# Two-phase raw-Bass post-LN layer: per-token head attention with rotary embedding, then a gated FFN, both software-pipelined with split float32r matmuls

A Trainium2 kernel in raw Bass, reviewed for correctness before it was run.

## The reference

~~~python
import numpy as np
import jax
import jax.numpy as jnp
def _softmax(x, axis=-1):
    return jax.nn.softmax(x, axis=axis)
def _gelu(x):
    return jax.nn.gelu(x, approximate=True)
def _silu(x):
    return jax.nn.silu(x)
def _sigmoid(x):
    return jax.nn.sigmoid(x)
def _layernorm(x, axis=-1, eps=1e-05):
    m = jnp.mean(x, axis=axis, keepdims=True)
    v = jnp.var(x, axis=axis, keepdims=True)
    return (x - m) / jnp.sqrt(v + eps)
def _scatter_add(tgt, idx, src, axis=0):
    return tgt.at[idx].add(src)
def _segment_sum(src, seg, n):
    return jax.ops.segment_sum(src, seg, n)
kernel_name = 'mk_seq_postln_d1_jaxref_r4_3ed2c7'
def setup_inputs(seed: int=0):
    np.random.seed(seed)
    _w = jnp.asarray
    def _L0_attn_setup():
        import jax, jax.numpy as jnp
        import numpy as np
        N_EMBD = 512
        N_HEADS = 16
        HEAD_DIM = N_EMBD // N_HEADS
        THETA = 10000.0
        def _rope_tables(seq_len, head_dim):
            inv = 1.0 / THETA ** (jnp.arange(0, head_dim, 2, dtype=jnp.float32) / head_dim)
            pos = jnp.arange(seq_len, dtype=jnp.float32)
            freqs = jnp.outer(pos, inv)
            return (jnp.cos(freqs)[None, :, None, :], jnp.sin(freqs)[None, :, None, :])
        def _apply_rope(t, cos, sin):
            B, S, H, D = t.shape
            tr = t.reshape(B, S, H, D // 2, 2)
            x0, x1 = (tr[..., 0], tr[..., 1])
            r0 = x0 * cos - x1 * sin
            r1 = x0 * sin + x1 * cos
            return jnp.stack([r0, r1], axis=-1).reshape(B, S, H, D)
        key = jax.random.key(seed)
        ks = jax.random.split(key, 9)
        B, S, E = (4, 512, N_EMBD)
        scale = 1.0 / np.sqrt(E)
        inp = {'x': jax.random.normal(ks[0], (B, S, E), dtype=jnp.float32), 'Wq': jax.random.normal(ks[1], (E, E), dtype=jnp.float32) * scale, 'bq': jnp.zeros((E,), dtype=jnp.float32), 'Wk': jax.random.normal(ks[2], (E, E), dtype=jnp.float32) * scale, 'bk': jnp.zeros((E,), dtype=jnp.float32), 'Wv': jax.random.normal(ks[3], (E, E), dtype=jnp.float32) * scale, 'bv': jnp.zeros((E,), dtype=jnp.float32), 'Wo': jax.random.normal(ks[4], (E, E), dtype=jnp.float32) * scale, 'bo': jnp.zeros((E,), dtype=jnp.float32)}
        return inp
    _L0_attn_in = _L0_attn_setup()
    def _L0_ffn_setup():
        import jax, jax.numpy as jnp
        import numpy as np
        HIDDEN = 512
        INTER = 1408
        B, S = (2, 512)
        def _ternary(key, shape):
            return jax.random.randint(key, shape, -1, 2).astype(jnp.float32)
        key = jax.random.key(seed)
        ks = jax.random.split(key, 7)
        x = jax.random.normal(ks[0], (B, S, HIDDEN), dtype=jnp.float32)
        gate_w = _ternary(ks[1], (INTER, HIDDEN))
        up_w = _ternary(ks[2], (INTER, HIDDEN))
        down_w = _ternary(ks[3], (HIDDEN, INTER))
        gate_s = jax.random.uniform(ks[4], (INTER,), minval=0.01, maxval=0.1, dtype=jnp.float32)
        up_s = jax.random.uniform(ks[5], (INTER,), minval=0.01, maxval=0.1, dtype=jnp.float32)
        down_s = jax.random.uniform(ks[6], (HIDDEN,), minval=0.01, maxval=0.1, dtype=jnp.float32)
        return {'x': x, 'gate_w': gate_w, 'up_w': up_w, 'down_w': down_w, 'gate_s': gate_s, 'up_s': up_s, 'down_s': down_s}
    _L0_ffn_in = _L0_ffn_setup()
    _d = {'L0_attn_x': _L0_attn_in['x'], 'L0_attn_Wq': _L0_attn_in['Wq'], 'L0_attn_bq': _L0_attn_in['bq'], 'L0_attn_Wk': _L0_attn_in['Wk'], 'L0_attn_bk': _L0_attn_in['bk'], 'L0_attn_Wv': _L0_attn_in['Wv'], 'L0_attn_bv': _L0_attn_in['bv'], 'L0_attn_Wo': _L0_attn_in['Wo'], 'L0_attn_bo': _L0_attn_in['bo'], 'L0_ffn_gate_w': _L0_ffn_in['gate_w'], 'L0_ffn_up_w': _L0_ffn_in['up_w'], 'L0_ffn_down_w': _L0_ffn_in['down_w'], 'L0_ffn_gate_s': _L0_ffn_in['gate_s'], 'L0_ffn_up_s': _L0_ffn_in['up_s'], 'L0_ffn_down_s': _L0_ffn_in['down_s']}
    _x0 = _d['L0_attn_x']
    _d['L0_attn_x'] = jax.random.normal(jax.random.fold_in(jax.random.key(seed), 1), (8, 1024, 512), dtype=_x0.dtype)
    del _x0
    return _d
def reference(L0_attn_x, L0_attn_Wq, L0_attn_bq, L0_attn_Wk, L0_attn_bk, L0_attn_Wv, L0_attn_bv, L0_attn_Wo, L0_attn_bo, L0_ffn_gate_w, L0_ffn_up_w, L0_ffn_down_w, L0_ffn_gate_s, L0_ffn_up_s, L0_ffn_down_s):
    def _L0_attn_ref(x, Wq, bq, Wk, bk, Wv, bv, Wo, bo):
        import jax, jax.numpy as jnp
        import numpy as np
        N_EMBD = 512
        N_HEADS = 16
        HEAD_DIM = N_EMBD // N_HEADS
        THETA = 10000.0
        def _rope_tables(seq_len, head_dim):
            inv = 1.0 / THETA ** (jnp.arange(0, head_dim, 2, dtype=jnp.float32) / head_dim)
            pos = jnp.arange(seq_len, dtype=jnp.float32)
            freqs = jnp.outer(pos, inv)
            return (jnp.cos(freqs)[None, :, None, :], jnp.sin(freqs)[None, :, None, :])
        def _apply_rope(t, cos, sin):
            B, S, H, D = t.shape
            tr = t.reshape(B, S, H, D // 2, 2)
            x0, x1 = (tr[..., 0], tr[..., 1])
            r0 = x0 * cos - x1 * sin
            r1 = x0 * sin + x1 * cos
            return jnp.stack([r0, r1], axis=-1).reshape(B, S, H, D)
        B, S, E = x.shape
        H, D = (N_HEADS, HEAD_DIM)
        q = (x @ Wq.T + bq).reshape(B, S, H, D)
        k = (x @ Wk.T + bk).reshape(B, S, H, D)
        v = (x @ Wv.T + bv).reshape(B, S, H, D)
        cos, sin = _rope_tables(S, D)
        q = _apply_rope(q, cos, sin)
        k = _apply_rope(k, cos, sin)
        qk = jnp.einsum('bshd,bstd->bsht', q, k) / jnp.sqrt(jnp.float32(D))
        att = jax.nn.softmax(qk, axis=-1)
        out = jnp.einsum('bsht,bstd->bshd', att, v)
        out = jnp.swapaxes(out, 1, 2).reshape(B, S, E)
        return out @ Wo.T + bo
    def _L0_ffn_ref(x, gate_w, up_w, down_w, gate_s, up_s, down_s):
        import jax, jax.numpy as jnp
        import numpy as np
        HIDDEN = 512
        INTER = 1408
        B, S = (2, 512)
        def _ternary(key, shape):
            return jax.random.randint(key, shape, -1, 2).astype(jnp.float32)
        b, s, h = x.shape
        xf = x.reshape(b * s, h)
        g = jnp.einsum('th,ih->ti', xf, gate_w) * gate_s
        u = jnp.einsum('th,ih->ti', xf, up_w) * up_s
        hdn = jax.nn.silu(g) * u
        out = jnp.einsum('ti,hi->th', hdn, down_w) * down_s
        return out.reshape(b, s, -1)
    x = L0_attn_x
    x = _layernorm(x + _L0_attn_ref(x, L0_attn_Wq, L0_attn_bq, L0_attn_Wk, L0_attn_bk, L0_attn_Wv, L0_attn_bv, L0_attn_Wo, L0_attn_bo), axis=-1)
    x = _layernorm(x + _L0_ffn_ref(x, L0_ffn_gate_w, L0_ffn_up_w, L0_ffn_down_w, L0_ffn_gate_s, L0_ffn_up_s, L0_ffn_down_s), axis=-1)
    return x
_drawn_inputs = setup_inputs
def setup_inputs(seed=0):
    import zlib
    import numpy as np
    out = dict(_drawn_inputs(seed))
    spreads = {'L0_attn_bq': (0.0, 0.1),
     'L0_attn_bk': (0.0, 0.1),
     'L0_attn_bv': (0.0, 0.1),
     'L0_attn_bo': (0.0, 0.1)}
    factors = {}
    for name, (base, spread) in spreads.items():
        noise = np.random.default_rng([zlib.crc32(name.encode()), seed]).standard_normal(out[name].shape)
        drawn = base * np.exp(spread * noise) if base else spread * noise
        out[name] = jnp.asarray(drawn.astype(out[name].dtype))
    for name, factor in factors.items():
        out[name] = (out[name] * factor).astype(out[name].dtype)
    return out
~~~

## The kernel

A first version; none has passed the check yet.

The kernel runs a whole post-layernorm block as two hand-synchronised Bass programs. Phase one handles 64 tiles of 128 tokens: QKV projection, rotary, 16×16 attention among the heads of each token by block-masked matmuls, output projection and the first layernorm. It also splits the FFN weights into float32r high and low parts in DRAM. Phase two keeps those split weights resident and streams blocks of 512 rows through gate/up, SiLU, down projection and the second layernorm. Large products are computed as hi·hi + hi·lo + lo·hi for near-fp32 accuracy, and five engine programs overlap through fixed step lags.

~~~python
from contextlib import ExitStack
import concourse.bass as bass
from concourse import mybir
ALU = mybir.AluOpType
ACT = mybir.ActivationFunctionType
AX = mybir.AxisListType
F32 = mybir.dt.float32
F32R = mybir.dt.float32r
P = 128
E = 512
H = 16
D = E // H
KE = E // P
C = 4
B4 = 4
A8 = 8
I = B4 * A8
INTER = 1408
NJ = INTER // P
CHUNK = 2 * KE * P + E
FFN = NJ * CHUNK
EPS = 1e-5
SCALE = float(D) ** -0.5
def at_least(eng, sem, count):
    if isinstance(count, int) and count <= 0:
        return
    eng.wait_ge(sem, count)
def steps(eng, step, peel, total, tail):
    for n in range(peel):
        step(n // 2, n % 2)
    with eng.Fori(peel // 2, total // 2) as i:
        for u in range(2):
            step(i, u)
    for n in range(total, total + tail):
        step(n // 2, n % 2)
def tile_of(i, u, lag, count):
    m, half, par = 2 * i + (u - lag), i + (u - lag) // 2, (u - lag) % 2
    if isinstance(m, int) and not 0 <= m < count:
        return None
    return m, half, par
def attention_phase(nc, x_cols, x_rows, rope, w_qkvo, biases, ffn_w, eye, head_mask, x1, ffn_hi, ffn_lo):
    TILES = x_cols.shape[0]
    LAGS = 8
    SLABS = TILES // 2
    SLAB = FFN // SLABS
    assert SLAB * SLABS == FFN
    with ExitStack() as ctx:
        def sb(name, shape, dt=F32):
            return ctx.enter_context(nc.sbuf_tensor(name, shape, dt))
        def bank(name):
            return ctx.enter_context(nc.psum_tensor(name, [P, E], F32))
        def sem(name):
            return ctx.enter_context(nc.semaphore(name))
        w_raw = sb("w_raw", [P, 2, KE, E])
        w_hi = sb("w_hi", [P, 4, KE, E], F32R)
        w_lo = sb("w_lo", [P, 4, KE, E], F32R)
        bias = sb("bias", [P, 4, E])
        ident = sb("ident", [P, P])
        own_token = sb("own_token", [P, A8])
        xc = sb("xc", [P, 2, KE, P])
        xc_hi = sb("xc_hi", [P, 2, KE, P], F32R)
        xc_lo = sb("xc_lo", [P, 2, KE, P], F32R)
        rot = sb("rot", [P, 2, 2, D])
        qk_in = sb("qk_in", [P, 2, E])
        qk_cos = sb("qk_cos", [P, 2, E])
        qk_sin = sb("qk_sin", [P, 2, E])
        qk_rot = sb("qk_rot", [P, 2, E])
        v_in = sb("v_in", [P, E])
        qT = sb("qT", [P, 2, I, H])
        kX = sb("kX", [P, 2, I, C, H])
        vT = sb("vT", [P, 2, B4, H, A8])
        v8 = sb("v8", [P, 2, B4, P])
        prob = sb("prob", [P, 2, A8 * C, H])
        top = sb("top", [P, A8 * C])
        total = sb("total", [P, A8 * C])
        over = sb("over", [P, A8 * C])
        probN = sb("probN", [P, C, H, A8])
        probX = sb("probX", [P, C * B4, H, A8])
        aT_hi = sb("aT_hi", [P, 2, B4, P], F32R)
        aT_lo = sb("aT_lo", [P, 2, B4, P], F32R)
        res = sb("res", [P, 2, E])
        res_bo = sb("res_bo", [P, 2, E])
        y = sb("y", [P, 2, E])
        stats = sb("stats", [P, 6])
        mean_var = sb("mean_var", [P, 2, 2])
        rstd = sb("rstd", [P, 2])
        power = sb("power", [P, 1])
        x1_out = sb("x1_out", [P, 2, E])
        f_raw = sb("f_raw", [P, SLAB])
        f_hi = sb("f_hi", [P, SLAB], F32R)
        f_lo = sb("f_lo", [P, SLAB], F32R)
        ps_qkv = [bank("ps_q"), bank("ps_k"), bank("ps_v")]
        ps_s, ps_p, ps_vt, ps_a, ps_o = bank("ps_s"), bank("ps_p"), bank("ps_vt"), bank("ps_a"), bank("ps_o")
        w_loaded = [sem(f"w_loaded{w}") for w in range(4)]
        w_hi_done, w_lo_done = sem("w_hi_done"), sem("w_lo_done")
        const_loaded = sem("const_loaded")
        kX_zeroed, power_set, idle_cleared = sem("kX_zeroed"), sem("power_set"), sem("idle_cleared")
        xc_loaded = [sem(f"xc_loaded{u}") for u in range(2)]
        rot_loaded = [sem(f"rot_loaded{u}") for u in range(2)]
        res_loaded = [sem(f"res_loaded{u}") for u in range(2)]
        x1_stored = [sem(f"x1_stored{u}") for u in range(2)]
        f_loaded, f_hi_done, f_lo_done = sem("f_loaded"), sem("f_hi_done"), sem("f_lo_done")
        f_hi_stored, f_lo_stored = sem("f_hi_stored"), sem("f_lo_stored")
        xhi_done, xlo_done = sem("xhi_done"), sem("xlo_done")
        proj_done = [sem(f"proj_done_{w}") for w in "qkv"]
        biased = [sem(f"biased_{w}") for w in "qkv"]
        cos_done = [sem(f"cos_done_{w}") for w in "qk"]
        sin_done = [sem(f"sin_done_{w}") for w in "qk"]
        rotated = [sem(f"rotated_{w}") for w in "qk"]
        turned = [sem(f"turned_{w}") for w in "qkv"]
        scores_done, max_done, sub_done, exp_done = sem("scores_done"), sem("max_done"), sem("sub_done"), sem("exp_done")
        sum_done, over_done, prob_done = sem("sum_done"), sem("over_done"), sem("prob_done")
        probT_done, spread_done, vt_done, v8_done = sem("probT_done"), sem("spread_done"), sem("vt_done"), sem("v8_done")
        av_done, ahi_done, alo_done, o_done = sem("av_done"), sem("ahi_done"), sem("alo_done"), sem("o_done")
        res_added, y_done, stats_done, aggr_done = sem("res_added"), sem("y_done"), sem("stats_done"), sem("aggr_done")
        rstd_ready, x1_done = sem("rstd_ready"), sem("x1_done")
        block = ctx.enter_context(nc.Block())
        @block.sync
        def _(sp):
            for w in range(4):
                if w >= 2:
                    sp.wait_ge(w_hi_done, w - 1)
                    sp.wait_ge(w_lo_done, w - 1)
                sp.dma_start(w_raw[:, w % 2], w_qkvo[w]).then_inc(w_loaded[w], 16)
                if w == 1:
                    for k in range(4):
                        sp.dma_start(bias[:, k], biases[k:k + 1, :].to_broadcast([P, E])).then_inc(const_loaded, 16)
                    sp.dma_start(ident[:, :], eye).then_inc(const_loaded, 16)
                    sp.dma_start(own_token[:, :], head_mask).then_inc(const_loaded, 16)
            def step(i, u):
                if t := tile_of(i, u, 0, TILES):
                    n, half, par = t
                    at_least(sp, xhi_done, n - 1)
                    at_least(sp, xlo_done, n - 1)
                    sp.dma_start(xc[:, par], x_cols[n]).then_inc(xc_loaded[par], 16)
                    at_least(sp, rotated[1], n - 1)
                    sp.dma_start(rot[:, par], rope[n % rope.shape[0]]).then_inc(rot_loaded[par], 16)
                if t := tile_of(i, u, 3, TILES):
                    n, half, par = t
                    at_least(sp, res_added, n - 1)
                    sp.dma_start(res[:, par], x_rows[n]).then_inc(res_loaded[par], 16)
                if u == 0 and (t := tile_of(i, u, 2, TILES)):
                    slab = t[1]
                    at_least(sp, f_hi_done, slab)
                    at_least(sp, f_lo_done, slab)
                    sp.dma_start(f_raw[:, :], ffn_w[slab]).then_inc(f_loaded, 16)
                if u == 0 and (t := tile_of(i, u, 4, TILES)):
                    slab = t[1]
                    sp.wait_ge(f_hi_done, slab + 1)
                    sp.dma_start(ffn_hi[slab], f_hi[:, :].bitcast(F32)).then_inc(f_hi_stored, 16)
                    sp.wait_ge(f_lo_done, slab + 1)
                    sp.dma_start(ffn_lo[slab], f_lo[:, :].bitcast(F32)).then_inc(f_lo_stored, 16)
                if t := tile_of(i, u, 7, TILES):
                    n, half, par = t
                    sp.wait_ge(x1_done, n + 1)
                    sp.dma_start(x1[n], x1_out[:, par]).then_inc(x1_stored[par], 16)
            steps(sp, step, LAGS, TILES, LAGS)
            for u in range(2):
                sp.wait_ge(x1_stored[u], 16 * (TILES // 2))
            sp.wait_ge(f_hi_stored, 16 * SLABS)
            sp.wait_ge(f_lo_stored, 16 * SLABS)
        @block.tensor
        def _(pe):
            pe.wait_ge(const_loaded, 16 * 6)
            pe.wait_ge(idle_cleared, 1)
            def project(out, hi, lo, w, sem_done):
                for k in range(KE):
                    pe.matmul(out, hi[:, k], w_hi[:, w, k], start=(k == 0), stop=False)
                    pe.matmul(out, hi[:, k], w_lo[:, w, k], start=False, stop=False)
                    last = pe.matmul(out, lo[:, k], w_hi[:, w, k], start=False, stop=(k == KE - 1))
                last.then_inc(sem_done, 1)
            def step(i, u):
                if t := tile_of(i, u, 1, TILES):
                    n, half, par = t
                    pe.wait_ge(xhi_done, n + 1)
                    pe.wait_ge(xlo_done, n + 1)
                    for w in range(3):
                        if isinstance(n, int) and n == 0:
                            pe.wait_ge(w_hi_done, w + 1)
                            pe.wait_ge(w_lo_done, w + 1)
                        at_least(pe, biased[w], n)
                        project(ps_qkv[w][:, :], xc_hi[:, par], xc_lo[:, par], w, proj_done[w])
                if t := tile_of(i, u, 3, TILES):
                    n, half, par = t
                    pe.wait_ge(prob_done, n + 1)
                    at_least(pe, spread_done, n)
                    for c in range(C):
                        last = pe.transpose(ps_p[:, c * P:(c + 1) * P],
                                            probN[:, c].rearrange("p t a -> p (t a)"), ident[:, :])
                    last.then_inc(probT_done, 1)
                if t := tile_of(i, u, 2, TILES):
                    n, half, par = t
                    pe.wait_ge(turned[0], n + 1)
                    pe.wait_ge(turned[1], n + 1)
                    at_least(pe, sub_done, n)
                    for a in range(A8):
                        for b in range(B4):
                            last = pe.matmul(ps_s[32 * b:32 * b + H, a * C * H:(a + 1) * C * H],
                                             qT[:, par, A8 * b + a],
                                             kX[:, par, A8 * b + a].rearrange("p c t -> p (c t)"),
                                             start=True, stop=True, skip_group_check=True)
                    last.then_inc(scores_done, 1)
                    pe.wait_ge(turned[2], n + 1)
                    at_least(pe, v8_done, n)
                    for b in range(B4):
                        last = pe.transpose(ps_vt[:, b * P:(b + 1) * P],
                                            vT[:, par, b].rearrange("p h a -> p (h a)"), ident[:, :])
                    last.then_inc(vt_done, 1)
                if t := tile_of(i, u, 4, TILES):
                    n, half, par = t
                    if isinstance(n, int) and n == 0:
                        pe.wait_ge(w_hi_done, 4)
                        pe.wait_ge(w_lo_done, 4)
                    pe.wait_ge(ahi_done, n + 1)
                    pe.wait_ge(alo_done, n + 1)
                    at_least(pe, y_done, n)
                    project(ps_o[:, :], aT_hi[:, par], aT_lo[:, par], 3, o_done)
                if t := tile_of(i, u, 3, TILES):
                    n, half, par = t
                    pe.wait_ge(spread_done, n + 1)
                    pe.wait_ge(v8_done, n + 1)
                    at_least(pe, ahi_done, n)
                    at_least(pe, alo_done, n)
                    for b in range(B4):
                        for c in range(C):
                            last = pe.matmul(ps_a[32 * c:32 * c + 32, b * P:(b + 1) * P],
                                             v8[:, par, b, 32 * c:32 * c + 32],
                                             probX[:, c * B4 + b].rearrange("p h a -> p (h a)"),
                                             start=True, stop=True, skip_group_check=True)
                    last.then_inc(av_done, 1)
            steps(pe, step, LAGS, TILES, LAGS)
        @block.scalar
        def _(act):
            for w in range(4):
                act.wait_ge(w_loaded[w], 16)
                act.activation(w_hi[:, w], w_raw[:, w % 2], ACT.Copy).then_inc(w_hi_done, 1)
            act.wait_ge(const_loaded, 16 * 6)
            def step(i, u):
                if t := tile_of(i, u, 3, TILES):
                    n, half, par = t
                    act.wait_ge(sub_done, n + 1)
                    act.activation(prob[:, par], prob[:, par], ACT.Exp, scale=SCALE).then_inc(exp_done, 1)
                if t := tile_of(i, u, 4, TILES):
                    n, half, par = t
                    act.wait_ge(av_done, n + 1)
                    at_least(act, o_done, n - 1)
                    act.activation(aT_hi[:, par].rearrange("p b r -> p (b r)"), ps_a[:, :], ACT.Copy)\
                        .then_inc(ahi_done, 1)
                if t := tile_of(i, u, 0, TILES):
                    n, half, par = t
                    act.wait_ge(xc_loaded[par], 16 * (half + 1))
                    at_least(act, proj_done[2], n - 1)
                    act.activation(xc_hi[:, par], xc[:, par], ACT.Copy).then_inc(xhi_done, 1)
                if u == 0 and (t := tile_of(i, u, 2, TILES)):
                    slab = t[1]
                    act.wait_ge(f_loaded, 16 * (slab + 1))
                    at_least(act, f_hi_stored, 16 * slab)
                    at_least(act, f_lo_done, slab)
                    act.activation(f_hi[:, :], f_raw[:, :], ACT.Copy).then_inc(f_hi_done, 1)
                if t := tile_of(i, u, 3, TILES):
                    n, half, par = t
                    act.wait_ge(probT_done, n + 1)
                    at_least(act, av_done, n)
                    for a in range(A8):
                        last = act.activation(
                            probX[:, :, :, a],
                            ps_p[:, :].rearrange("p (cb used h) -> p cb used h", used=2, h=H)[:, :, 0],
                            ACT.Copy, scale=own_token[:, a:a + 1])
                    last.then_inc(spread_done, 1)
                if t := tile_of(i, u, 2, TILES):
                    n, half, par = t
                    act.wait_ge(vt_done, n + 1)
                    at_least(act, av_done, n - 1)
                    act.activation(v8[:, par].rearrange("p b r -> p (b r)"), ps_vt[:, :], ACT.Copy)\
                        .then_inc(v8_done, 1)
            steps(act, step, LAGS, TILES, LAGS)
        @block.gpsimd
        def _(pool):
            pool.memset(kX[:, :, :, :, :], 0.0).then_inc(kX_zeroed, 1)
            pool.memset(power[:, :], -0.5).then_inc(power_set, 1)
            pool.wait_ge(power_set, 1)
            def step(i, u):
                if t := tile_of(i, u, 5, TILES):
                    n, half, par = t
                    pool.wait_ge(aggr_done, n + 1)
                    pool.tensor_tensor(rstd[:, par:par + 1], mean_var[:, par, 1:2], power[:, :], ALU.pow)\
                        .then_inc(rstd_ready, 1)
                if t := tile_of(i, u, 0, TILES):
                    n, half, par = t
                    pool.wait_ge(xhi_done, n + 1)
                    pool.tensor_tensor(xc_lo[:, par], xc[:, par], xc_hi[:, par].bitcast(F32), ALU.subtract)\
                        .then_inc(xlo_done, 1)
                if t := tile_of(i, u, 4, TILES):
                    n, half, par = t
                    if isinstance(n, int) and n == 0:
                        pool.wait_ge(const_loaded, 16 * 6)
                    pool.wait_ge(res_loaded[par], 16 * (half + 1))
                    at_least(pool, y_done, n - 1)
                    pool.tensor_tensor(res_bo[:, par], res[:, par], bias[:, 3], ALU.add).then_inc(res_added, 1)
                if t := tile_of(i, u, 1, TILES):
                    n, half, par = t
                    pool.wait_ge(rot_loaded[par], 16 * (half + 1))
                    for w in range(2):
                        pool.wait_ge(biased[w], n + 1)
                        at_least(pool, rotated[w], n)
                        pool.tensor_tensor(qk_cos[:, w].rearrange("p (h d) -> p h d", h=H),
                                           qk_in[:, w].rearrange("p (h d) -> p h d", h=H),
                                           rot[:, par, 0].unsqueeze(1).to_broadcast([P, H, D]), ALU.mult)\
                            .then_inc(cos_done[w], 1)
                if u == 0 and (t := tile_of(i, u, 2, TILES)):
                    slab = t[1]
                    pool.wait_ge(f_hi_done, slab + 1)
                    at_least(pool, f_lo_stored, 16 * slab)
                    pool.tensor_tensor(f_lo[:, :], f_raw[:, :], f_hi[:, :].bitcast(F32), ALU.subtract)\
                        .then_inc(f_lo_done, 1)
            steps(pool, step, LAGS, TILES, LAGS)
        @block.vector
        def _(dve):
            for w in range(4):
                dve.wait_ge(w_hi_done, w + 1)
                dve.tensor_tensor(w_lo[:, w], w_raw[:, w % 2], w_hi[:, w].bitcast(F32), ALU.subtract)\
                   .then_inc(w_lo_done, 1)
            dve.wait_ge(const_loaded, 16 * 6)
            dve.wait_ge(kX_zeroed, 1)
            dve.memset(ps_s[:, :], 0.0).then_inc(idle_cleared, 1)
            def turn(w, n, par):
                if w == 0:
                    at_least(dve, scores_done, n - 1)
                    dve.wait_ge(rotated[0], n + 1)
                    last = dve.transpose(qT[:, par].rearrange("p i h -> p h i"),
                                         qk_rot[:, 0].rearrange("p (h d) -> p h d", h=H))
                elif w == 1:
                    dve.wait_ge(rotated[1], n + 1)
                    for c in range(C):
                        last = dve.transpose(kX[32 * c:32 * c + 32, par, :, c].rearrange("p i h -> p h i"),
                                             qk_rot[32 * c:32 * c + 32, 1].rearrange("p (h d) -> p h d", h=H))
                else:
                    at_least(dve, vt_done, n - 1)
                    dve.wait_ge(biased[2], n + 1)
                    last = dve.transpose(vT[:, par].rearrange("p b h a -> p h b a"),
                                         v_in[:, :].rearrange("p (h b a) -> p h b a", h=H, b=B4))
                last.then_inc(turned[w], 1)
            def step(i, u):
                if t := tile_of(i, u, 3, TILES):
                    n, half, par = t
                    scores = ps_s[:, :].rearrange("p (g t) -> p g t", t=H)
                    dve.wait_ge(scores_done, n + 1)
                    dve.tensor_reduce(top[:, :], scores, AX.X, ALU.max).then_inc(max_done, 1)
                    dve.wait_ge(max_done, n + 1)
                    dve.tensor_tensor(prob[:, par], scores, top[:, :].unsqueeze(2).to_broadcast([P, A8 * C, H]),
                                      ALU.subtract).then_inc(sub_done, 1)
                if t := tile_of(i, u, 5, TILES):
                    n, half, par = t
                    dve.wait_ge(o_done, n + 1)
                    dve.wait_ge(res_added, n + 1)
                    dve.tensor_tensor(y[:, par], ps_o[:, :], res_bo[:, par], ALU.add).then_inc(y_done, 1)
                    dve.wait_ge(y_done, n + 1)
                    dve.bn_stats(stats[:, :], y[:, par]).then_inc(stats_done, 1)
                if t := tile_of(i, u, 4, TILES):
                    n, half, par = t
                    dve.wait_ge(ahi_done, n + 1)
                    at_least(dve, stats_done, 2 * (n - 1) + 1)
                    dve.tensor_tensor(aT_lo[:, par].rearrange("p b r -> p (b r)"), ps_a[:, :],
                                      aT_hi[:, par].rearrange("p b r -> p (b r)").bitcast(F32), ALU.subtract)\
                       .then_inc(alo_done, 1)
                if t := tile_of(i, u, 5, TILES):
                    n, half, par = t
                    if isinstance(n, int):
                        dve.wait_ge(stats_done, 2 * n + 1)
                    dve.bn_aggr(mean_var[:, par], stats[:, :]).then_inc(stats_done, 1)
                    dve.wait_ge(stats_done, 2 * n + 2)
                    dve.tensor_scalar(mean_var[:, par, 1:2], mean_var[:, par, 1:2], EPS, None, ALU.add)\
                       .then_inc(aggr_done, 1)
                if t := tile_of(i, u, 3, TILES):
                    n, half, par = t
                    dve.wait_ge(exp_done, n + 1)
                    dve.tensor_reduce(total[:, :], prob[:, par], AX.X, ALU.add).then_inc(sum_done, 1)
                    dve.wait_ge(sum_done, n + 1)
                    dve.reciprocal(over[:, :], total[:, :]).then_inc(over_done, 1)
                    dve.wait_ge(over_done, n + 1)
                    at_least(dve, probT_done, n)
                    dve.tensor_tensor(probN[:, :].rearrange("p c t a -> p a c t"),
                                      prob[:, par].rearrange("p (a c) t -> p a c t", a=A8),
                                      over[:, :].rearrange("p (a c) -> p a c", a=A8).unsqueeze(3)
                                      .to_broadcast([P, A8, C, H]), ALU.mult).then_inc(prob_done, 1)
                if t := tile_of(i, u, 1, TILES):
                    n, half, par = t
                    dve.wait_ge(rot_loaded[par], 16 * (half + 1))
                    for w in range(2):
                        dve.wait_ge(proj_done[w], n + 1)
                        at_least(dve, rotated[w], n)
                        at_least(dve, cos_done[w], n)
                        dve.tensor_tensor(qk_in[:, w], ps_qkv[w][:, :], bias[:, w], ALU.add).then_inc(biased[w], 1)
                        dve.wait_ge(biased[w], n + 1)
                        pair = qk_in[:, w].rearrange("p (h k two) -> p h k two", h=H, two=2)
                        dve.tensor_tensor(qk_sin[:, w].rearrange("p (h k two) -> p h k two", h=H, two=2),
                                          pair[:, :, :, ::-1],
                                          rot[:, par, 1].rearrange("p (k two) -> p k two", two=2).unsqueeze(1)
                                          .to_broadcast([P, H, D // 2, 2]), ALU.mult).then_inc(sin_done[w], 1)
                    dve.wait_ge(proj_done[2], n + 1)
                    at_least(dve, turned[2], n)
                    dve.tensor_tensor(v_in[:, :], ps_qkv[2][:, :], bias[:, 2], ALU.add).then_inc(biased[2], 1)
                    for w in range(2):
                        dve.wait_ge(cos_done[w], n + 1)
                        dve.wait_ge(sin_done[w], n + 1)
                        at_least(dve, turned[w], n)
                        dve.tensor_tensor(qk_rot[:, w], qk_cos[:, w], qk_sin[:, w], ALU.add).then_inc(rotated[w], 1)
                        if w == 0:
                            turn(2, n, par)
                        turn(w, n, par)
                if t := tile_of(i, u, 5, TILES):
                    n, half, par = t
                    dve.wait_ge(rstd_ready, n + 1)
                    at_least(dve, x1_stored[par], 16 * half)
                    dve.tensor_scalar(x1_out[:, par], y[:, par], mean_var[:, par, 0:1], rstd[:, par:par + 1],
                                      ALU.subtract, ALU.mult).then_inc(x1_done, 1)
            steps(dve, step, LAGS, TILES, LAGS)
def ffn_phase(nc, x1, ffn_hi, ffn_lo, scales, down_s, eye, out):
    BLOCKS = x1.shape[0] // 4
    T4 = 4
    SLABS = ffn_hi.shape[0]
    x1_blocks = x1.rearrange("(m t) p e -> m p t e", t=T4)
    out_blocks = out.rearrange("(m t) p e -> m t p e", t=T4)
    with ExitStack() as ctx:
        def sb(name, shape, dt=F32):
            return ctx.enter_context(nc.sbuf_tensor(name, shape, dt))
        def bank(name):
            return ctx.enter_context(nc.psum_tensor(name, [P, E], F32))
        def sem(name):
            return ctx.enter_context(nc.semaphore(name))
        wf_hi = sb("wf_hi", [P, NJ, CHUNK], F32R)
        wf_lo = sb("wf_lo", [P, NJ, CHUNK], F32R)
        idn = sb("idn", [P, P])
        gu_scale = sb("gu_scale", [P, 2, NJ])
        dscale = sb("dscale", [P, E])
        xr = sb("xr", [P, 2, T4, E])
        xT_hi = sb("xT_hi", [P, 2, KE, E], F32R)
        xT_lo = sb("xT_lo", [P, 2, KE, E], F32R)
        act_g = sb("act_g", [P, E])
        hid = sb("hid", [P, E])
        hid_hi = sb("hid_hi", [P, 2, E], F32R)
        hid_lo = sb("hid_lo", [P, 2, E], F32R)
        z = sb("z", [P, T4, E])
        st = sb("st", [P, T4, 6])
        mv = sb("mv", [P, T4, 2])
        rs = sb("rs", [P, T4])
        pw = sb("pw", [P, T4])
        pair_bank = [[bank(f"ps_{n}{b}") for n in "gu"] for b in range(2)]
        acc = [bank(f"acc{t}") for t in range(T4)]
        hi_loaded = [sem(f"hi_loaded{j}") for j in range(NJ)]
        lo_loaded = [sem(f"lo_loaded{j}") for j in range(NJ)]
        c_loaded, pw_set = sem("c_loaded"), sem("pw_set")
        xr_loaded = [sem(f"xr_loaded{u}") for u in range(2)]
        out_stored = sem("out_stored")
        gu_done, silu_done, hid_done, hhi_done, hlo_done, down_done = (
            sem("gu_done"), sem("silu_done"), sem("hid_done"), sem("hhi_done"), sem("hlo_done"), sem("down_done"))
        tr_done, xThi_done, xTlo_done = sem("tr_done"), sem("xThi_done"), sem("xTlo_done")
        acc_read, z_added, st_done, mv_done, rs_done, z_done = (
            sem("acc_read"), sem("z_added"), sem("st_done"), sem("mv_done"), sem("rs_done"), sem("z_done"))
        T_AT = {3: 0, 6: 1}
        order = []
        for j in range(NJ):
            order.append(("chunk", j))
            if j in T_AT:
                order.append(("turn", T_AT[j]))
        SLOTS = len(order)
        assert SLOTS % 2 == 1
        def slot(u, item):
            return pair_bank[(SLOTS * u + order.index(item)) % 2]
        def wait_slot(pe, i, u, item):
            s = order.index(item) - 2
            m = 2 * i + u
            if s < 0:
                s, m = s + SLOTS, m - 1
            kind, k = order[s]
            if kind == "turn":
                if not isinstance(m, int) or 0 <= m < BLOCKS:
                    at_least(pe, xThi_done, 4 * m + 2 * k + 2)
                    at_least(pe, xTlo_done, 4 * m + 2 * k + 2)
            elif not isinstance(m, int) or 1 <= m < BLOCKS + 1:
                at_least(pe, silu_done, NJ * (m - 1) + k + 1)
                at_least(pe, hid_done, NJ * (m - 1) + k + 1)
        LAGS = 2
        block = ctx.enter_context(nc.Block())
        @block.sync
        def _(sp):
            sp.dma_start(idn[:, :], eye).then_inc(c_loaded, 16)
            sp.dma_start(xr[:, 0], x1_blocks[0]).then_inc(xr_loaded[0], 16)
            sp.dma_start(gu_scale[:, :, :], scales).then_inc(c_loaded, 16)
            sp.dma_start(dscale[:, :], down_s.to_broadcast([P, E])).then_inc(c_loaded, 16)
            hi_src = ffn_hi.rearrange("s p c -> p s c")
            lo_src = ffn_lo.rearrange("s p c -> p s c")
            SW = FFN // SLABS
            def load_chunk(dst, src, j, loaded):
                lo, end, parts = j * CHUNK, (j + 1) * CHUNK, 0
                while lo < end:
                    s, off = lo // SW, lo % SW
                    whole = (end - lo) // SW if off == 0 else 0
                    if whole:
                        n = whole * SW
                        sp.dma_start(dst[:, j, lo - j * CHUNK:lo - j * CHUNK + n].bitcast(F32)
                                     .rearrange("p (s c) -> p s c", c=SW), src[:, s:s + whole]).then_inc(loaded, 16)
                    else:
                        n = min(SW - off, end - lo)
                        sp.dma_start(dst[:, j, lo - j * CHUNK:lo - j * CHUNK + n].bitcast(F32),
                                     src[:, s, off:off + n]).then_inc(loaded, 16)
                    lo += n
                    parts += 1
                return parts
            for j in range(NJ):
                hi_parts[j] = load_chunk(wf_hi, hi_src, j, hi_loaded[j])
                lo_parts[j] = load_chunk(wf_lo, lo_src, j, lo_loaded[j])
            def step(i, u):
                if t := tile_of(i, u, 0, BLOCKS):
                    m, half, par = t
                    if not (isinstance(m, int) and m == 0):
                        at_least(sp, z_added, T4 * (m - 1))
                        sp.dma_start(xr[:, par], x1_blocks[m]).then_inc(xr_loaded[par], 16)
                if t := tile_of(i, u, 2, BLOCKS):
                    m, half, par = t
                    for r in range(T4):
                        sp.wait_ge(z_done, T4 * m + r + 1)
                        sp.dma_start(out_blocks[m, r], z[:, r]).then_inc(out_stored, 16)
            steps(sp, step, LAGS, BLOCKS, LAGS)
            sp.wait_ge(out_stored, 16 * T4 * BLOCKS)
        @block.tensor
        def _(pe):
            pe.wait_ge(c_loaded, 48)
            def gate_up(i, u, j):
                m, half, par = tile_of(i, u, 1, BLOCKS)
                banks = slot(u, ("chunk", j))
                if j == 0:
                    pe.wait_ge(xThi_done, 4 * m + 4)
                    pe.wait_ge(xTlo_done, 4 * m + 4)
                if isinstance(m, int) and m == 0:
                    pe.wait_ge(hi_loaded[j], 16 * hi_parts[j])
                    pe.wait_ge(lo_loaded[j], 16 * lo_parts[j])
                wait_slot(pe, i, u, ("chunk", j))
                for g in range(2):
                    for k in range(KE):
                        cols = slice((g * KE + k) * P, (g * KE + k + 1) * P)
                        pe.matmul(banks[g][:, :], wf_hi[:, j, cols], xT_hi[:, par, k], start=(k == 0), stop=False)
                        pe.matmul(banks[g][:, :], wf_lo[:, j, cols], xT_hi[:, par, k], start=False, stop=False)
                        last = pe.matmul(banks[g][:, :], wf_hi[:, j, cols], xT_lo[:, par, k],
                                         start=False, stop=(k == KE - 1))
                last.then_inc(gu_done, 1)
            def down(i, u, lag, j):
                m, half, par = tile_of(i, u, lag, BLOCKS)
                hp = (NJ * par + j) % 2
                pe.wait_ge(hhi_done, NJ * m + j + 1)
                pe.wait_ge(hlo_done, NJ * m + j + 1)
                if j == 0:
                    at_least(pe, acc_read, T4 * m)
                wd = slice(2 * KE * P, CHUNK)
                for r in range(T4):
                    rows = slice(r * P, (r + 1) * P)
                    pe.matmul(acc[r][:, :], hid_hi[:, hp, rows], wf_hi[:, j, wd], start=(j == 0), stop=False)
                    pe.matmul(acc[r][:, :], hid_hi[:, hp, rows], wf_lo[:, j, wd], start=False, stop=False)
                    last = pe.matmul(acc[r][:, :], hid_lo[:, hp, rows], wf_hi[:, j, wd],
                                     start=False, stop=(j == NJ - 1))
                last.then_inc(down_done, 1)
            def turn(i, u, s):
                m, half, par = tile_of(i, u, 0, BLOCKS)
                banks = slot(u, ("turn", s))
                pe.wait_ge(xr_loaded[par], 16 * (half + 1))
                wait_slot(pe, i, u, ("turn", s))
                if s == 1:
                    pe.wait_ge(xThi_done, 4 * m + 2)
                    pe.wait_ge(xTlo_done, 4 * m + 2)
                for g in range(2):
                    k = 2 * s + g
                    for r in range(T4):
                        last = pe.transpose(banks[g][:, r * P:(r + 1) * P], xr[:, par, r, k * P:(k + 1) * P],
                                            idn[:, :])
                last.then_inc(tr_done, 1)
            def step(i, u):
                for j in range(NJ):
                    if tile_of(i, u, 1, BLOCKS):
                        gate_up(i, u, j)
                    if j == 0 and tile_of(i, u, 2, BLOCKS):
                        down(i, u, 2, NJ - 1)
                    if j > 0 and tile_of(i, u, 1, BLOCKS):
                        down(i, u, 1, j - 1)
                    if j in T_AT and tile_of(i, u, 0, BLOCKS):
                        turn(i, u, T_AT[j])
            steps(pe, step, LAGS, BLOCKS, LAGS)
        @block.scalar
        def _(act):
            act.wait_ge(c_loaded, 48)
            def hidden(i, u, j):
                m, half, par = tile_of(i, u, 1, BLOCKS)
                c = NJ * m + j
                hp = (NJ * par + j) % 2
                act.wait_ge(gu_done, c + 1)
                at_least(act, hid_done, c)
                act.activation(act_g[:, :], slot(u, ("chunk", j))[0][:, :], ACT.Silu,
                               scale=gu_scale[:, 0, j:j + 1]).then_inc(silu_done, 1)
                act.wait_ge(hid_done, c + 1)
                at_least(act, down_done, c - 1)
                act.activation(hid_hi[:, hp], hid[:, :], ACT.Copy).then_inc(hhi_done, 1)
            def step(i, u):
                for j in range(NJ):
                    if tile_of(i, u, 1, BLOCKS):
                        hidden(i, u, j)
                    if j in T_AT and tile_of(i, u, 0, BLOCKS):
                        m, half, par = tile_of(i, u, 0, BLOCKS)
                        act.wait_ge(tr_done, 2 * m + T_AT[j] + 1)
                        if T_AT[j] == 0:
                            at_least(act, gu_done, NJ * (m - 1))
                        for g in range(2):
                            act.activation(xT_hi[:, par, 2 * T_AT[j] + g], slot(u, ("turn", T_AT[j]))[g][:, :],
                                           ACT.Copy).then_inc(xThi_done, 1)
            steps(act, step, LAGS, BLOCKS, LAGS)
        @block.gpsimd
        def _(pool):
            pool.memset(pw[:, :], -0.5).then_inc(pw_set, 1)
            pool.wait_ge(pw_set, 1)
            def step(i, u):
                if t := tile_of(i, u, 2, BLOCKS):
                    m, half, par = t
                    for r in range(T4):
                        pool.wait_ge(acc_read, T4 * m + r + 1)
                        pool.tensor_tensor(z[:, r], z[:, r], xr[:, par, r], ALU.add).then_inc(z_added, 1)
                    pool.wait_ge(mv_done, m + 1)
                    pool.tensor_tensor(rs[:, :], mv[:, :, 1], pw[:, :], ALU.pow).then_inc(rs_done, 1)
            steps(pool, step, LAGS, BLOCKS, LAGS)
        @block.vector
        def _(dve):
            dve.wait_ge(c_loaded, 48)
            def hidden(i, u, j):
                m, half, par = tile_of(i, u, 1, BLOCKS)
                c = NJ * m + j
                hp = (NJ * par + j) % 2
                dve.wait_ge(silu_done, c + 1)
                at_least(dve, hhi_done, c)
                at_least(dve, hlo_done, c)
                dve.scalar_tensor_tensor(out=hid[:, :], in0=slot(u, ("chunk", j))[1][:, :],
                                         scalar=gu_scale[:, 1, j:j + 1], in1=act_g[:, :],
                                         op0=ALU.mult, op1=ALU.mult).then_inc(hid_done, 1)
                dve.wait_ge(hhi_done, c + 1)
                if j == 3:
                    at_least(dve, st_done, 8 * (m - 1) + 4)
                dve.tensor_tensor(hid_lo[:, hp], hid[:, :], hid_hi[:, hp].bitcast(F32), ALU.subtract)\
                   .then_inc(hlo_done, 1)
            def read_sums(m):
                dve.wait_ge(down_done, NJ * (m + 1))
                for r in range(T4):
                    at_least(dve, out_stored, 16 * T4 * m)
                    dve.tensor_tensor(z[:, r], acc[r][:, :], dscale[:, :], ALU.mult).then_inc(acc_read, 1)
            def stats_of(m):
                for r in range(T4):
                    dve.wait_ge(z_added, T4 * m + r + 1)
                    dve.bn_stats(st[:, r], z[:, r]).then_inc(st_done, 1)
            def moments(m):
                if isinstance(m, int):
                    dve.wait_ge(st_done, 8 * m + 4)
                for r in range(T4):
                    dve.bn_aggr(mv[:, r], st[:, r]).then_inc(st_done, 1)
                dve.wait_ge(st_done, 8 * m + 8)
                dve.tensor_scalar(mv[:, :, 1], mv[:, :, 1], EPS, None, ALU.add).then_inc(mv_done, 1)
            def normalise(m):
                dve.wait_ge(rs_done, m + 1)
                for r in range(T4):
                    dve.tensor_scalar(z[:, r], z[:, r], mv[:, r, 0:1], rs[:, r:r + 1],
                                      ALU.subtract, ALU.mult).then_inc(z_done, 1)
            def step(i, u):
                for j in range(NJ):
                    if tile_of(i, u, 1, BLOCKS):
                        hidden(i, u, j)
                    if t := tile_of(i, u, 2, BLOCKS):
                        if j == 0:
                            read_sums(t[0])
                        if j == 2:
                            stats_of(t[0])
                        if j == 3:
                            moments(t[0])
                        if j == 5:
                            normalise(t[0])
                    if j in T_AT and tile_of(i, u, 0, BLOCKS):
                        m, half, par = tile_of(i, u, 0, BLOCKS)
                        s = T_AT[j]
                        for g in range(2):
                            dve.wait_ge(xThi_done, 4 * m + 2 * s + g + 1)
                            dve.tensor_tensor(xT_lo[:, par, 2 * s + g], slot(u, ("turn", s))[g][:, :],
                                              xT_hi[:, par, 2 * s + g].bitcast(F32), ALU.subtract)\
                               .then_inc(xTlo_done, 1)
            steps(dve, step, LAGS, BLOCKS, LAGS)
hi_parts, lo_parts = {}, {}
def post_ln_layer(nc, x_cols, x_rows, rope, w_qkvo, biases, ffn_w, scales, down_s, eye, head_mask, out):
    tiles = x_cols.shape[0]
    x1 = nc.dram_tensor("x1_rows", [tiles, P, E], F32, kind="Internal").ap()
    ffn_hi = nc.dram_tensor("ffn_hi", [tiles // 2, P, 2 * FFN // tiles], F32, kind="Internal").ap()
    ffn_lo = nc.dram_tensor("ffn_lo", [tiles // 2, P, 2 * FFN // tiles], F32, kind="Internal").ap()
    attention_phase(nc, x_cols, x_rows, rope, w_qkvo, biases, ffn_w, eye, head_mask, x1, ffn_hi, ffn_lo)
    ffn_phase(nc, x1, ffn_hi, ffn_lo, scales, down_s, eye, out)
def kernel(**inputs):
    import numpy as np
    import concourse.bacc as bacc
    from concourse import mybir as mb
    from concourse.bass_utils import run_bass_kernel_spmd
    x = np.asarray(inputs["L0_attn_x"])
    NB, S, _ = x.shape
    TB = S // P
    con = np.ascontiguousarray
    by_tile = x.reshape(NB, TB, A8, B4, C, E).transpose(0, 1, 4, 3, 2, 5).reshape(NB * TB, P, E)
    by_row = x.reshape(NB, H, TB, A8, E).transpose(0, 2, 1, 3, 4).reshape(NB * TB, P, E)
    T = lambda name: np.asarray(inputs[name]).T
    square = lambda w: w.reshape(KE, P, E).transpose(1, 0, 2)
    gate = T("L0_ffn_gate_w").reshape(KE, P, NJ, P).transpose(1, 2, 0, 3).reshape(P, NJ, KE * P)
    up = T("L0_ffn_up_w").reshape(KE, P, NJ, P).transpose(1, 2, 0, 3).reshape(P, NJ, KE * P)
    down = T("L0_ffn_down_w").reshape(NJ, P, E).transpose(1, 0, 2)
    slabs = NB * TB // 2
    ffn = np.concatenate([gate, up, down], axis=2).reshape(P, slabs, FFN // slabs).transpose(1, 0, 2)
    inv = (1.0 / np.float32(10000.0) ** (np.arange(0, D, 2, dtype=np.float32) / np.float32(D))).astype(np.float32)
    angle = np.outer(np.arange(S, dtype=np.float32), inv).astype(np.float32)
    cos, sin = np.cos(angle).astype(np.float32), np.sin(angle).astype(np.float32)
    table = np.stack([np.stack([cos, cos], -1), np.stack([-sin, sin], -1)], 1).reshape(S, 2, D)
    table = table.reshape(TB, A8, B4, C, 2, D).transpose(0, 3, 2, 1, 4, 5).reshape(TB, P, 2, D)
    per_chunk = lambda name: np.asarray(inputs[name]).reshape(NJ, P).T
    arrays = {
        "x_cols": con(by_tile.reshape(NB * TB, P, KE, P).transpose(0, 3, 2, 1)),
        "x_rows": con(by_row),
        "rope": con(table),
        "w_qkvo": con(np.stack([square(T("L0_attn_W" + w)) for w in "qkvo"])),
        "biases": con(np.stack([np.asarray(inputs["L0_attn_b" + w]) for w in "qkvo"])),
        "ffn_w": con(ffn),
        "scales": con(np.stack([per_chunk("L0_ffn_gate_s"), per_chunk("L0_ffn_up_s")], 1)),
        "down_s": con(np.asarray(inputs["L0_ffn_down_s"]).reshape(1, E)),
        "eye": np.eye(P, dtype=np.float32),
        "head_mask": con(np.tile(np.eye(A8, dtype=np.float32), (H, 1))),
    }
    nc = bacc.Bacc("TRN2", target_bir_lowering=False, num_devices=1)
    args = [nc.dram_tensor(name, a.shape, mb.dt.from_np(a.dtype), kind="ExternalInput").ap()
            for name, a in arrays.items()]
    out = nc.dram_tensor("out", (NB * TB, P, E), mb.dt.float32, kind="ExternalOutput").ap()
    post_ln_layer(nc, *args, out)
    got = run_bass_kernel_spmd(nc, [arrays], core_ids=[0]).results[0]["out"]
    return con(got.reshape(NB, TB, H, A8, E).transpose(0, 2, 1, 3, 4).reshape(NB, S, E))
~~~

## The check

The check is the build for the chip, then a run in the instruction-level simulator with its race detector on. The run must end, and the outputs must be finite and agree with the reference within bounds. The ways it can end:

A. it passes
B. a data race: two accesses to the same memory (SBUF, PSUM or DRAM) that nothing orders, a PSUM bank conflict among them
C. a semaphore race: a wait that different increments can meet, or an increment or clear that is not ordered with a wait and can change what the wait sees
D. deadlock or hang: instructions wait on each other for ever, whether the build finds the cycle, the simulator stops, or the run times out
E. NaN or inf turns up in an output or on the way
F. wrong values: finite, but they differ from the reference by more than the check allows
G. a read of memory that was never written or still holds another tile's data, or an access out of bounds
H. the build refuses the kernel: no space, an operand or instruction that the hardware rules do not allow, or a check of the builder such as low-precision accumulation
I. the chip stops the program with an error

## The review, before the run

**Space.** Phase one needs about 196,300 bytes per partition. Phase two needs about 207,650, mostly `wf_hi` and `wf_lo` at 67,584 each. The Trainium skill's SBUF page gives about 208 KiB (212,992) usable, so both fit, the second with 5 KB spare. Each phase takes exactly 8 PSUM banks. Semaphores number 61 and 42.

**Pipeline bounds.** `LAGS = 8` exceeds the largest lag of 7, so `Fori(4, 32)` sees only tiles 1 to 63. Every `n == 0` branch falls in the peeled integer steps. Phase two peels 2 steps for lags up to 2. Slabs: 16896 / 32 = 528, 32 loads and 32 stores of each kind.

**Phase one reuse.**
- `xc`: the load waits for `xhi_done` and `xlo_done` at n-1. `xc_hi` and `xc_lo` follow through `proj_done[2]`.
- `ps_qkv`: `at_least(pe, biased[w], n)`.
- `qk_in`, `qk_cos`, `qk_rot`: guarded by `rotated`, `cos_done` and `turned`.
- `kX`: its turn has no wait of its own for scores, but `turn(0)` runs earlier on the same engine with `scores_done` at n-1.
- `ps_a`: ACT reads first, DVE waits for `ahi_done`, and PE waits for both, so the bank has no collision.
- `aT_lo`: covered because ACT waited for `o_done` at n-1 before `ahi_done`.
- `stats`: in the loop `bn_aggr` has no direct wait. The `aT_lo` step already waited for `2 * (n - 1) + 1`, which is the same tile. The tail uses the integer wait.
- `y` and `mean_var` are rewritten after `x1_out` of tile n-2 on in-order DVE, with self-waits between. This is write-after-read only.

**Deadlock.** At step s, each wait points to an earlier step or to an instruction that can run first in step s. The tightest chain is DVE sub, ACT exp, DVE `probN`, PE transpose, ACT spread, PE AV. PE, ACT and DVE issue in that order. SP's slab store precedes the ACT and Pool waits on it without a cycle.

**Phase two slots.** 13 slots per step alternate between two bank pairs. In step 0 both turns use the same pair, and the `s == 1` wait covers it. In step 16 the turns are absent. Chunk 5 then reuses chunk 2's bank, but chunk 4 already waited for chunk 3. `acc` is guarded by `acc_read >= 4*m`, `hid_hi` by `down_done >= c - 1`, and `z` by `out_stored >= 64*m`.

**Semaphores.** Shared DMA counters (`const_loaded` 96, `c_loaded` 48, `hi_loaded`, `lo_loaded`) are waited only at full totals, and `out_stored` also at `64*m`, the total of all earlier blocks. Parity semaphores have one transfer in flight.

**Layout.** Token order (c, b, a) makes each 32-partition quadrant one c. Block transposes give `qT[32c+d, i, h]`, and zeroed `kX` isolates c in the K=128 contraction. `own_token` selects a in the AV product. Output column b·128 + c·32 + d matches the rows of Wo. Rows (h, a) match `by_row` and the final transpose. The rotary table signs match the swapped pair.

**Uninitialised reads.** The idle half-quadrants of `ps_s` are cleared by `dve.memset(ps_s[:, :], 0.0)`. They become a finite 1/16 after softmax and are dropped by `[:, :, 0]`. The PSUM page says a starting matmul clears written-bits, not data, so the zeros survive.

**Numerics.** The maximum is subtracted before Exp, variance is the population kind, and the split products are near fp32.

**Least trust.** The build. `wf_hi` and `wf_lo` are float32r matmul operands filled by plain DMAs through `.bitcast(F32)`. A verifier that wants a rounding producer would object. The DMA page makes a float32r destination a cast, allowed only from GpSimd, which explains the bitcast. Other acceptance risks are the DVE transpose into a three-free-dimension view, `::-1`, `ALU.pow` on Pool, and many register-valued waits in the loop. Semaphore reuse across the two blocks, if any, is not traced here. No line shown is provably refused.

A 0.53, B 0.06, C 0.05, D 0.04, E 0.02, F 0.06, G 0.03, H 0.20, I 0.01

Forecast: A.

## The result

The version passed the check.

## Why

No earlier try and no run with a part left out is shown. The account below therefore rests on the code and on the single pass. Every slip named here is not run.

**Loop bounds.** Phase one calls `steps` with a peel of 8, and its largest lag is 7. The first loop trip, i = 4 and u = 0, gives tile 1 at lag 7. The last, i = 31 and u = 1, gives tile 63 at lag 0. The loop never needs the range test that `tile_of` can apply only to integers. A peel of 6 would start at i = 3 and ask the x1 store for tile -1.

**Statistics on one engine.** Inside the loop `bn_aggr` has no wait of its own on `bn_stats`. The wait stands earlier in the step, at `at_least(dve, stats_done, 2 * (n - 1) + 1)` in the lag-4 part. There n is one larger than at lag 5, so the value is 2n + 1 for the lag-5 tile. Moving the `aT_lo` subtraction below `bn_aggr` would leave a read after write with nothing between. The Trainium skill's VectorE page says the pipeline drain does not make that safe.

**Idle score rows.** The score matmuls write 16 of every 32 partitions of `ps_s`, while the reductions read all 128. `dve.memset(ps_s[:, :], 0.0)` and `pe.wait_ge(idle_cleared, 1)` give the rest finite values. After softmax they are 1/16, and `[:, :, 0]` drops them. Without the memset those rows would be read unwritten.

**Layout.** A token at s = 128·tb + 16a + 4b + c goes to output row 64h + 8tb + a, column 128b + 32c + d. `by_tile` orders partitions (c, b, a), and `by_row` orders rows (h, a). `aT_hi[:, par, b]` has partitions 32c + d, which are the rows of `w_hi[:, 3, b]`. Swapping b and c on one side would give finite wrong values.

**Phase two bank pairs.** The order has 13 items, with the turns at positions 4 and 8. In step 0 both turns land on pair 0, and the chunk wait between them is skipped because m is 0. Only `pe.wait_ge(xThi_done, 4 * m + 2)` and its `xTlo_done` partner keep the second turn off unread data. In step 1, chunk 1 takes pair 0 again with its slot wait skipped. The chunk 0 wait for `4 * m + 4` has already covered both turns.

**The z buffer.** `z` is single-buffered. `at_least(dve, out_stored, 16 * T4 * m)` holds `read_sums` until all earlier blocks are stored. Without it the sums could overwrite rows that a DMA is still reading.

**Redundant guards.** Some waits are doubled by others. The `kX` rewrite is covered by the `scores_done` wait in `turn(0)`. PE order also puts the scores of tile n-2 (step n) before the projection of tile n (step n + 1). Dropping one such wait need not break anything.

**Between the phases.** Phase two reads `x1`, `ffn_hi` and `ffn_lo` from DRAM. SP ends phase one by waiting for all 64 tile stores and all 32 slab stores of each kind.

**Not settled.** The pass does not show the numeric margin or which guards are needed. It does not show whether the end of the block would have ordered the phases without SP's closing waits. The builder accepted float32r operands loaded through `.bitcast(F32)`, but its rule is not shown.

## On a chip

The ScalarE page gives measured errors of up to 165 ULP for exp and says each table is a fitted spline, so agreement on a chip with Exp and Silu remains to be measured. Nothing shown gives a chip run or timing, and that Pool's `ALU.pow` and the DVE transposes into strided views act there as in the simulator rests on nothing shown.

## The review in hindsight

The forecast was right. What decided it was following waits to the place where they stand instead of demanding one beside each access. It tied the unguarded `bn_aggr` to the `aT_lo` wait "for `2 * (n - 1) + 1`, which is the same tile". It found the step-0 collision of both turns on one pair and the wait that covers it. It also showed that chunk 5's slot in step 16 is safe because "chunk 4 already waited for chunk 3"; chunk 8, whose slot wait is skipped there too, is covered in the same way by chunk 7's wait for chunk 6, which the review does not mention. Its layout paragraph stated the output column and the row order (h, a) that the odd reshape in the reference calls for.

Two passages are thinner than the rest. The deadlock paragraph states that each wait points backwards and gives one chain. The SP slab loop, where load, rounding, subtraction and store all wait on one another, gets one sentence without counts. The handover through DRAM is not examined: the review mentions only "Semaphore reuse across the two blocks", while the closing waits on `x1_stored`, `f_hi_stored` and `f_lo_stored` order the data itself. Both places hold.

The 0.20 on a build refusal was a fair reserve. No line shown decides whether float32r operands filled by a bitcast DMA are accepted, and the pass settles that for this kernel.

## What to carry to other kernels

In a hand-synchronised pipeline with lags, check that the peel is at least the largest lag, then work the first and last loop trips with numbers. Where slots rotate over an odd number of items, trace the first and last steps apart, because items can be missing there and the usual slot wait skipped. When a read lacks its own wait, look for an earlier wait on the same engine and convert its tile number to the lag at hand. Look for such a wait behind a read after write on VectorE too: the Trainium skill's VectorE page says the pipeline drain does not make it safe.
